# A change to a kernel

A Trainium2 kernel in raw Bass. Each change is traced through the code before it is run; then its result is given, and at the end why.

## The inputs

From the reference program:

~~~python
kernel_name = 'mk_conv_preact_d4_conv_nhwc256_r4_b1da8f'
~~~

The reference program's inputs, by name, type and shape:

~~~text
x: float32 [2, 64, 64, 64]
L0_conv_gcn_weight: float32 [256, 256]
L0_conv_gcn_bias: float32 [256]
L0_conv_gcn_qw: float32 [64, 256]
L0_conv_gcn_qb: float32 [64]
L0_conv_gcn_kw: float32 [64, 256]
L0_conv_gcn_kb: float32 [64]
L0_conv_gcn_vw: float32 [256, 256]
L0_conv_gcn_vb: float32 [256]
L0_conv_qw: float32 [64, 256]
L0_conv_qb: float32 [64]
L0_conv_kw: float32 [64, 256]
L0_conv_kb: float32 [64]
L0_conv_vw: float32 [256, 256]
L0_conv_vb: float32 [256]
L1_conv_W_in: float32 [256, 64]
L1_conv_W_conv: float32 [128, 1, 4]
L1_conv_b_conv: float32 [128]
L1_conv_W_xproj: float32 [36, 128]
L1_conv_W_dt: float32 [128, 4]
L1_conv_b_dt: float32 [128]
L1_conv_A_log: float32 [128, 16]
L1_conv_D_param: float32 [128]
L1_conv_W_out: float32 [64, 128]
L1_conv_gamma: float32 [64]
L1_conv_beta: float32 [64]
L2_conv_t_norm_w: float32 [2, 64]
L2_conv_t_Win: float32 [2, 64, 296]
L2_conv_t_Wconv: float32 [2, 160, 4]
L2_conv_t_bconv: float32 [2, 160]
L2_conv_t_dt_bias: float32 [2, 8]
L2_conv_t_A_log: float32 [2, 8]
L2_conv_t_D: float32 [2, 8]
L2_conv_t_gn_w: float32 [2, 128]
L2_conv_t_Wout: float32 [2, 128, 64]
L2_conv_b_norm_w: float32 [2, 64]
L2_conv_b_Win: float32 [2, 64, 296]
L2_conv_b_Wconv: float32 [2, 160, 4]
L2_conv_b_bconv: float32 [2, 160]
L2_conv_b_dt_bias: float32 [2, 8]
L2_conv_b_A_log: float32 [2, 8]
L2_conv_b_D: float32 [2, 8]
L2_conv_b_gn_w: float32 [2, 128]
L2_conv_b_Wout: float32 [2, 128, 64]
L3_conv_t_norm_w: float32 [2, 64]
L3_conv_t_Win: float32 [2, 64, 296]
L3_conv_t_Wconv: float32 [2, 160, 4]
L3_conv_t_bconv: float32 [2, 160]
L3_conv_t_dt_bias: float32 [2, 8]
L3_conv_t_A_log: float32 [2, 8]
L3_conv_t_D: float32 [2, 8]
L3_conv_t_gn_w: float32 [2, 128]
L3_conv_t_Wout: float32 [2, 128, 64]
L3_conv_b_norm_w: float32 [2, 64]
L3_conv_b_Win: float32 [2, 64, 296]
L3_conv_b_Wconv: float32 [2, 160, 4]
L3_conv_b_bconv: float32 [2, 160]
L3_conv_b_dt_bias: float32 [2, 8]
L3_conv_b_A_log: float32 [2, 8]
L3_conv_b_D: float32 [2, 8]
L3_conv_b_gn_w: float32 [2, 128]
L3_conv_b_Wout: float32 [2, 128, 64]
~~~

## The kernel

This version passes the check below. Parts that the changes do not touch are left out, as marked.

~~~python
from contextlib import ExitStack
import concourse.bass as bass
from concourse import mybir
F32 = mybir.dt.float32
BF16 = mybir.dt.bfloat16
ALU = mybir.AluOpType
ACT = mybir.ActivationFunctionType
AX = mybir.AxisListType
NB, L, CH = 2, 64, 64
P = NB * CH
TOK = L * L
BANK = 512
NCHUNK = TOK // BANK
NGROUP = L // 8
NH, HP, NS = 8, 16, 16
PADL = L + 3
S1 = 16
J1 = 4
NK1 = L // J1
SEQ1 = NB * J1
WORK = 6400
LAST1 = S1 + 2
LN_EXP = "natural_log_exp_and_others"
TANH_EXP = "exp_and_others"
LOG1P = (2.00000000788, 0.666663159351, 0.400248537234, 0.279614188352, 0.281746572615)
CONST_COLS = [("ident", 128), ("mean64", 128), ("pair", 128), ("ssum", 128), ("diag2", 64), ("toward", 64), ("stack", 64),
              ("restart", 512), ("dec_rhs", 512), ("dec_lhs", 128), ("thirds", 3), ("means", 48), ("pick0", 128), ("pick1", 128), ("two", 1), ("mask16", 16), ("maskbc", 16), ("ones", 128), ("eps6", 1), ("eps6x4", 1), ("eps5", 1),
              ("interp", 512), ("wy", 64)]
CALL_COLS = [("wx", 128), ("cxa", 128), ("cxb", 128), ("wbc", 128), ("cbca", 128), ("cbcb", 128),
# ... lines 30 to 35 left out
def width(cols):
    return sum(n for _, n in cols)
def spans(cols):
    at, out = 0, {}
    for name, n in cols:
        out[name] = (at, at + n)
        at += n
    return out
def program(nc, x, consts, pool_sel, state_sel, l0w, l1w, callw, out):
    ctx = ExitStack()
    with ctx:
        sems = {}
        def sb(name, cols):
            return ctx.enter_context(nc.sbuf_tensor(name, [128, cols], F32))[:, :]
        def sg(name):
            if name not in sems:
                sems[name] = ctx.enter_context(nc.semaphore(name))
            return sems[name]
        class Order:
            def __init__(self, eng, name, base=0):
                self.eng, self.name, self.base, self.n = eng, name, base, 0
            def __call__(self, ins):
                self.n += 1
                ins.then_inc(sg(self.name), 1)
                self.eng.wait_ge(sg(self.name), self.base + self.n)
        bank = [ctx.enter_context(nc.psum_tensor(f"bank{i}", [128, BANK], F32))[:, :] for i in range(8)]
        X = sb("X", TOK)
        Y = sb("Y", TOK)
        XP = sb("XP", 1 + L * PADL + 7)
        XN = XP[:, 0:TOK]
        Z2 = sb("Z2", 2 * TOK)
        O = sb("O", TOK)
        SS = sb("SS", TOK)
        SQ = sb("SQ", TOK)
# ... lines 70 to 76 left out
        def C(name, parts=128):
            a, b = Cs[name]
            return cst[0:parts, a:b]
# ... lines 80 to 83 left out
        def group_of(t3, direction, g):
            if direction == 0:
                return t3[:, :, 8 * g:8 * g + 8].rearrange("p i j -> p j i")
            return t3[:, 8 * g:8 * g + 8, :]
        def grid(t):
            return t.rearrange("p (q l) -> p q l", l=L)
        def xn_group(g):
            return XP3[:, 8 * g:8 * g + 8, 3:3 + L]
        NAMES = "MGC"
        kept = nc.dram_tensor("decays_kept", (3, 384, 512), BF16, kind="Internal").ap()
        squares = [O[:, BANK * h:BANK * h + BANK] for h in range(2)]
        gate, grown = O[:, 1024:1536], O[:, 1536:2048]
        SEQS = 8 * PADL
        X2 = [work[:, 1024 * i:1024 * i + 1024] for i in range(2)]
        XS = [[work[:, 2048 + SEQS * (2 * i + b):2048 + SEQS * (2 * i + b + 1)] for b in range(2)] for i in range(2)]
        BB = work[:, 4192:4704]
        LHS = [work[:, 5216 + 512 * i:5728 + 512 * i].bitcast(BF16) for i in range(2)]
        RHS = [SS[:, 2048 * i:2048 * i + 2048].bitcast(BF16) for i in range(2)]
        SPLITS = {name: extra[:, 768 * i:768 * i + 768].bitcast(BF16) for i, name in enumerate(NAMES)}
        SPLIT = {name: [extra[:, 256 * (3 * i + j):256 * (3 * i + j) + 256].bitcast(BF16) for j in range(3)]
                 for i, name in enumerate(NAMES)}
        C2 = extra[:, 2304:2816]
        TX, TBC = SQ[:, 0:512], SQ[:, 512:1024]
        GM = [SQ[:, 1024 + 512 * i:1536 + 512 * i] for i in range(2)]
        MM = [SQ[:, 2048 + 512 * i:2560 + 512 * i] for i in range(3)]
        DK = [SQ[:, 3584:4096], O[:, 2048:2560], O[:, 2560:3072]]
        wide = [4, 5, 7, 0, 1, 6, 3, 2]
        DT, dte, dtr, dty = (O[:, 512 * i:512 * i + 512] for i in range(4))
        dG, dH, dL, dC = (O[:, 2048 + 512 * i:2560 + 512 * i] for i in range(4))
        dM, rest_M, rest_G, rest_C = (SQ[:, 2048 + 512 * i:2560 + 512 * i] for i in range(4))
        token_scale, biased = dC, dL
        source, left_over = {"M": dM, "G": dG, "C": dC}, {"M": rest_M, "G": rest_G, "C": rest_C}
        z_banks = [4, 5, 7, 0, 4, 5, 7, 0, 4, 5, 7, 4, 5, 7, 4, 5]
        def folded(c):
            FW = FW2[c % 2]
            wx = [FW[:, 128 * t:128 * t + 128] for t in range(2)]
            wbc = [FW[:, 256 + 128 * t:384 + 128 * t] for t in range(2)]
            wog = [FW[:, 512 + 128 * h:640 + 128 * h] for h in range(2)]
            bias = [FW[:, 1600 + 64 * i:1664 + 64 * i].bitcast(BF16) for i in range(2)]
            return (wx, wbc, wog, FW[:, 768:1280], FW[:, 1280:1536].bitcast(BF16), bias, FW[:, 1728:1856],
                    small[:, 56 + c % 2:57 + c % 2])
        def weights_dt(c):
            return FW2[c % 2][:, 1856:1904]
        ones_b = FW2[0][:, 1536:1600].bitcast(BF16)
        expA = small[:, 16:17]
        w0, w1 = Y[:, 0:width(L0_COLS)], Y[:, 2320:2320 + width(L1_COLS)]
        assert width(L0_COLS) <= 2320 and 2320 + width(L1_COLS) <= TOK
        poolS, stateS = Z2[:, 0:2048], Z2[:, 2048:2048 + 4096]
        selBC = Z2[:, 6144:8192].bitcast(BF16)
        parts = [work[:, a:a + 256].bitcast(BF16) for a in (2560, 5632)]
        dt1, u1, z1 = ([SQ[:, a:a + 512], work[:, b:b + 512]] for a, b in ((3584, 3584), (2048, 4096), (2560, 4608)))
        rest = work[:, 3072:3584]
        hs = [Z2[:, 512 * i:512 * i + 512] for i in range(4)]
        c_copy = [Z2[:, 2048 + 512 * i:2560 + 512 * i] for i in range(4)]
        hc = [Y[:, 512 * i:512 * i + 512] for i in range(4)]
        st = SQ[:, 0:SEQ1 * PADL].rearrange("p (s l) -> p s l", l=PADL)
        def W0(name, parts=128):
            a, b = W0s[name]
            return w0[0:parts, a:b]
        def W1(name, parts=128):
            a, b = W1s[name]
            return w1[0:parts, a:b]
        x_tok = x.rearrange("b i j c -> b (i j) c")
        out_tok = out.rearrange("b i j c -> b (i j) c")
        Otok = O.rearrange("p (t b c) -> p t b c", b=2, c=64)
        ctx.enter_context(nc.allow_non_contiguous_dma("token-major rows of 64 channels"))
        block = ctx.enter_context(nc.Block())
        def rounds(eng, mod_pre, call, mod_post):
            for m in range(2):
                mod_pre(m)
                for n in range(2):
                    for d in range(2):
                        call(m, n, d, m * 4 + n * 2 + d)
                mod_post(m)
        def every(tau, period, offset, count, last=None):
            if last is not None and tau == last:
                return count - 1
            i, r = divmod(tau - offset, period)
            return i if r == 0 and 0 <= i < count - (last is not None) else None
        LAST, FIRST = L + 6, -9
        def kept_rows(name, g, b):
            return kept[NAMES.index(name), 48 * g + 24 * b:48 * g + 24 * b + 24, :]
        def decay_rows(eng, g, k, name):
            for b in range(NB):
                eng.dma_start(LHS[g % 2][32 * k + 6:32 * k + 30, :].rearrange("p (u b l) -> p u b l", b=2, l=L)[
                    :, :, b, :], kept_rows(name, g, b).rearrange("p (u l) -> p u l", l=L)).then_inc(
                        sg(f"decay_rows{g % 2}"), 16)
        def decay_cols(eng, g, k, name):
            for b in range(NB):
                at = 32 * k + 3 * b
                eng.dma_start(RHS[g % 2][at:at + 3, :].rearrange("j (h n) -> j h n", h=8),
                              kept_rows(name, g, b).rearrange("(h j) n -> j h n", j=3)).then_inc(
                    sg(f"decay_cols{g % 2}"), 16)
        def out_bank(g):
            return 7 if g < NGROUP - 1 else 6
        def z_at(i):
            return slice(TOK * (i % 2) + BANK * (i // 2), TOK * (i % 2) + BANK * (i // 2) + BANK)
        def z_due(tau):
            m, r = divmod(tau, 8)
            return 2 * m + (r == 4) if r in (2, 4) and 0 <= m < 8 else None
        def multiplied_by_dve(u):
            return (u - 1) % 8 in (7, 0, 4)
        def multiplied_until(u):
            return len([w for w in range(u + 1) if multiplied_by_dve(w)])
        def exponents_until(u):
            return u + 1 - multiplied_until(u)
        ABS_DVE = 24
        def taken_by_dve(u):
            return (u - 3) % 8 in (7, 0, 3)
        RH, RC = 4, 4
        def slots_of_states(slot, front):
            for s in range(S1):
                front(s, 0)
            for t in range(-2, NK1 * S1 + 5):
                slot(t)
        def next_front(t):
            return t // S1 + 1 if 0 <= t and t // S1 + 1 < NK1 else None
        def y_value(m, n, d):
            return m * 5 + n * 2 + d + 1
        @block.sync
        def _(sp):
            sp.dma_start(cst, consts).then_inc(sg("constants_loaded"), 16)
            for b in range(NB):
                sp.dma_start(Otok[:, :, b, :], x_tok[b].rearrange("(t p) c -> p t c", p=128)).then_inc(
                    sg("x_loaded"), 16)
            sp.dma_start(w0, l0w).then_inc(sg("stage0_weights_loaded"), 16)
            sp.dma_start(poolS, pool_sel).then_inc(sg("stage0_weights_loaded"), 16)
            sp.dma_start(w1, l1w).then_inc(sg("stage1_weights_loaded"), 16)
            sp.dma_start(stateS, state_sel).then_inc(sg("stage1_weights_loaded"), 16)
            for d in range(2):
                sp.dma_start(raws[d], callw[d]).then_inc(sg(f"block_weights_loaded{d}"), 16)
            def call(m, n, d, c):
                def rows_of_x(g):
                    sp.wait_ge(sg("normed"), c * 8 + g + 1)
                    if g >= 2:
                        sp.wait_ge(sg("x_projected"), c * 16 + 2 * (g - 1))
                        sp.wait_ge(sg("bc_projected"), c * 8 + g - 1)
                    a = SEQS * g
                    for b in range(NB):
                        own, dst = XP[64 * b:64 * b + 64, :], XS[g % 2][b]
                        sp.dma_start(dst[0:64, :], own[:, a + 1:a + 1 + SEQS]).then_inc(sg(f"x_rows{g % 2}"), 16)
                        sp.dma_start(dst[64:128, :], own[:, a:a + SEQS]).then_inc(sg(f"x_rows{g % 2}"), 16)
                def keep(name):
                    sp.wait_ge(sg(f"split_{name}"), c + 1)
                    sp.dma_start(kept[NAMES.index(name)].rearrange("(p j) n -> p (j n)", j=3), SPLITS[name]).then_inc(
                        sg(f"stored_{name}"), 16)
                def rows_of_decay(g):
                    if g >= 2:
                        sp.wait_ge(sg("decay_logs"), c * L + 8 * (g - 1))
                    decay_rows(sp, g, 0, "M")
                    decay_cols(sp, g, 0, "M")
                    decay_cols(sp, g, 1, "G")
                    decay_rows(sp, g, 1, "C")
                rows_of_x(0)
                rows_of_x(1)
                sp.wait_ge(sg("zeroed"), 1)
                keep("M")
# ... lines 241 to 266 left out
        def _(pe):
            mm, tr = nc.tensor.matmul, nc.tensor.transpose
            def groupnorm(g):
                pe.wait_ge(sg("gn_sum"), g + 1)
                mm(bank[7][:, 0:1], C("pair"), small[:, 0:1], start=True, stop=True).then_inc(sg("gn_mean"), 1)
                pe.wait_ge(sg("gn_square"), g + 1)
                mm(bank[7][:, 8:9], C("pair"), small[:, 2:3], start=True, stop=True).then_inc(sg("gn_var"), 1)
            def turn_in():
                pe.wait_ge(sg("constants_loaded"), 16)
                pe.wait_ge(sg("x_loaded"), 32)
                for k in range(8):
                    for t in range(4):
                        a = BANK * k + 128 * t
                        last = tr(bank[k][:, 128 * t:128 * t + 128], O[:, a:a + 128], ident)
                    last.then_inc(sg("in_turned"), 1)
            def turn_out():
                pe.wait_ge(sg("x_final"), 1)
                for k in range(8):
                    for t in range(4):
                        a = BANK * k + 128 * t
                        last = tr(bank[k][:, 128 * t:128 * t + 128], X[:, a:a + 128], ident)
                    last.then_inc(sg("out_in_psum"), 1)
            def stage0():
                def need(name):
                    pe.wait_ge(sg("stage0_dve"), DVE0.index(name) + 1)
                def done(ins):
                    ins.then_inc(sg("stage0_pe"), 1)
# ... lines 294 to 341 left out
                              xpT[:, 128 * hf:128 * hf + 128], start=(hf == 0), stop=(hf == 1))
                done(last)
                need("key")
                done(mm(bank[3][:, 0:16], SQ[0:64, 1728:1856], SQ[0:64, 1712:1728], start=True, stop=True))
                need("e2")
                done(tr(bank[4][0:16, 0:128], SQ[:, 1856:1872], ident))
                for hf in range(2):
                    mm(bank[5][0:16, 0:256], xpos[:, 16 * hf:16 * hf + 16], W0("v")[:, 256 * hf:256 * hf + 256],
                       start=(hf == 0), stop=False)
                done(mm(bank[5][0:16, 0:256], C("ones", 1)[:, 0:16], W0("vb", 1), start=False, stop=True))
                need("val")
                done(mm(bank[6][:, 0:256], SQ[0:16, 1888:2016], SQ[0:16, 2016:2272], start=True, stop=True))
                need("y")
                for hlo in range(4):
                    last = mm(bank[hlo // 2][:, 256 * (hlo % 2):256 * (hlo % 2) + 256],
                              C("interp")[:, 128 * hlo:128 * hlo + 128], SQ[:, 2272:2528], start=True, stop=True)
                done(last)
            def stage1():
                pe.wait_ge(sg("stage1_weights_loaded"), 32)
                xd, yz = SQ[:, 3072:3584], work[:, 1024:1536]
                pe.wait_ge(sg("s1_selectors"), 1)
                def front(s, f):
                    par = f % 2
                    if s == 0:
                        pe.wait_ge(sg("s1_staged"), 4 * f + 4)
                        mm(bank[0], W1("winx_a"), st[:, :, 3:3 + L], start=True, stop=False)
                        mm(bank[0], W1("winx_b"), st[:, :, 1:1 + L], start=False, stop=True).then_inc(
                            sg("s1_front_x"), 1)
                    if s == 4:
                        pe.wait_ge(sg("s1_u"), f + 1)
                        mm(bank[0], W1("wxp"), u1[par], start=True, stop=True).then_inc(sg("s1_dbl"), 1)
                    if s == 5:
                        if f >= 2:
                            pe.wait_ge(sg("s1_stored"), f - 1)
                        mm(bank[1], W1("wz"), st[:, :, 3:3 + L], start=True, stop=True).then_inc(
                            sg("s1_front_z"), 1)
                    if s == 8:
                        pe.wait_ge(sg("s1_xd"), f + 1)
                        pe.wait_ge(sg("s1_z"), f + 1)
                        mm(bank[1], W1("wdt")[96:128, :], xd[96:128, :], start=True, stop=True,
                           tile_position=(96, 0)).then_inc(sg("s1_dtp"), 1)
                def slot(t):
                    k, s = t // S1, t % S1
                    tb, ta = t + 2, t - 3
                    if tb < NK1 * S1:
                        part = parts[(tb // S1) % 2][0:96, :]
                        if tb % S1 == 0:
                            pe.wait_ge(sg("s1_split"), tb // S1 + 1)
                            pe.wait_ge(sg("s1_split_mid"), tb // S1 + 1)
                        if tb >= 2:
                            pe.wait_ge(sg("s1_dbu"), tb - 1)
                        one = 128 * (tb % S1)
                        mm(bank[4 + tb % 2], selBC[0:96, one:one + 128], part, start=True, stop=True).then_inc(
                            sg("s1_B"), 1)
                        if tb >= 1:
                            pe.wait_ge(sg("s1_c_copied"), tb)
                        mm(bank[6], selBC[0:96, 2048 + one:2176 + one], part, start=True, stop=True).then_inc(
                            sg("s1_C"), 1)
                    if next_front(t) is not None:
                        front(s, next_front(t))
                    if 0 <= ta < NK1 * S1:
                        pe.wait_ge(sg("s1_hc"), ta + 1)
                        if ta % S1 == 0 and ta >= S1:
                            pe.wait_ge(sg("s1_total"), ta // S1)
                        mm(bank[7], ident, hc[ta % 4], start=(ta % S1 == 0), stop=(ta % S1 == S1 - 1),
                           skip_group_check=True).then_inc(sg("s1_acc"), 1)
                    if k >= 1 and s == 4:
                        pe.wait_ge(sg("s1_gated"), k)
                        for b in range(NB):
                            last = mm(bank[1][64 * b:64 * b + 64, 0:256], W1("wout"), yz[:, 256 * b:256 * b + 256],
                                      start=True, stop=True)
                        last.then_inc(sg("s1_out"), 1)
                slots_of_states(slot, front)
                pe.wait_ge(sg("s1_stored"), NK1)
                for ch in range(NCHUNK):
                    mm(bank[ch], C("mean64"), O[:, BANK * ch:BANK * ch + BANK], start=True,
                       stop=True).then_inc(sg("ln_mean"), 1)
                for ch in range(NCHUNK):
                    pe.wait_ge(sg("ln_square"), ch + 1)
                    mm(bank[ch], C("mean64"), SQ[:, BANK * ch:BANK * ch + BANK], start=True,
                       stop=True).then_inc(sg("ln_var"), 1)
            def call(m, n, d, c):
                raw = raws[d]
                def W(name):
                    a, b = Ws[name]
                    return raw[:, a:b]
                (wxa, wxb), wbc, wog, Dhalf, bias_x, _, _, _ = folded(c)
                pe.wait_ge(sg("folded"), c + 1)
                pe.wait_ge(sg("y_ready"), y_value(m, n, d))
                order8 = (0, 2, 4, 6, 1, 3, 5, 7)
                for g in order8:
                    j, x_ = 32 * (g // 2), g % 2
                    mm(bank[2][j:j + 32, :], weights_dt(c)[:, 16 - 16 * x_:48 - 16 * x_], group_of(Y3, d, g),
                       start=(x_ == 0), stop=(x_ == 1), tile_position=(0, j), skip_group_check=True)
                for g in order8:
                    j, x_ = 32 * (g // 2), g % 2
                    pe.wait_ge(sg(f"squared{x_}"), c * 4 + g // 2 + 1)
                    last = mm(bank[3][j:j + 32, :], C("means")[:, 16 - 16 * x_:48 - 16 * x_],
                              SQ[:, BANK * g:BANK * g + BANK], start=(x_ == 0), stop=(x_ == 1),
                              tile_position=(0, j), skip_group_check=True)
# ... lines 442 to 450 left out
                def z(i):
                    pe.wait_ge(sg("normed"), c * NCHUNK + max(i // 2 + 1, min(i + 1, 4)))
                    earlier = [w for w in range(i) if z_banks[w] == z_banks[i]]
                    if earlier:
                        pe.wait_ge(sg("z_copied"), c * 16 + earlier[-1] + 1)
                    mm(bank[z_banks[i]], W(f"wz{i % 2}"), xn_group(i // 2), start=True, stop=True).then_inc(
                        sg("z_psum"), 1)
# ... lines 458 to 485 left out
                def scores(g):
                    pe.wait_ge(sg("bc_ready"), c * 8 + g + 1)
                    for u in range(8):
                        for b in range(NB):
                            h, a = slice(32 * b, 32 * b + 32), slice(64 * u, 64 * u + 64)
                            last = mm(bank[6][64 * b:64 * b + 64, a], BB[h, a], C2[h, a], start=True, stop=True,
                                      tile_position=(32 * b, 64 * b), skip_group_check=True)
                    last.then_inc(sg("scored"), 1)
                def decay_matmul(u, k):
                    r = (u // 8) % 2
                    a = L * (u % 8)
                    h = slice(32 * k, 32 * k + 32)
                    cols = RHS[r].rearrange("p (h n) -> p h n", h=8)[:, :, a:a + L]
                    return mm(bank[u % 3], LHS[r][h, 2 * a:2 * a + 128], cols[h, :, :], start=(k == 0), stop=(k == 1),
                              tile_position=(32 * k, 0), skip_group_check=True)
# ... lines 501 to 512 left out
                def decay_logs(u):
                    by = [w for w in range(u + 1) if taken_by_dve(w) == taken_by_dve(u)]
                    pe.wait_ge(sg(("abs_by_act", "abs_by_dve")[taken_by_dve(u)]),
                               c * (L - ABS_DVE, ABS_DVE)[taken_by_dve(u)] + len(by))
                    decay_matmul(u, 1).then_inc(sg("decay_logs"), 1)
# ... lines 518 to 580 left out
            stage0()
            groupnorm(1)
            stage1()
            rounds(pe, lambda m: groupnorm(m + 2), call, lambda m: None)
            turn_out()
        @block.scalar
        def _(act):
            A = nc.scalar.activation
            def groupnorm(g):
                act.wait_ge(sg("gn_centre"), g + 1)
                A(SQ, X, ACT.Square, bias=small[:, 1:2], accum_out=small[:, 2:3]).then_inc(sg("gn_square"), 1)
                act.wait_ge(sg("gn_var"), g + 1)
                A(small[:, 3:4], bank[7][:, 8:9], ACT.Ln, bias=C("eps5")).then_inc(sg("gn_log"), 1)
                act.wait_ge(sg("gn_log"), g + 1)
                A(small[:, 4:5], small[:, 3:4], ACT.Exp, scale=-0.5).then_inc(sg("gn_scale"), 1)
            def softplus_exp(prefix, v, e, r, base, bias):
                act.wait_ge(sg(prefix + "_added"), base + 1)
                A(e, v, ACT.Abs, bias=bias).then_inc(sg(prefix + "_abs"), 1)
                act.wait_ge(sg(prefix + "_abs"), base + 1)
                A(e, e, ACT.Exp, scale=-1.0).then_inc(sg(prefix + "_e"), 1)
                act.wait_ge(sg(prefix + "_e"), base + 1)
                A(r, e, ACT.Ln, bias=C("two")).then_inc(sg(prefix + "_log"), 1)
                act.wait_ge(sg(prefix + "_log"), base + 1)
                A(r, r, ACT.Exp, scale=-1.0).then_inc(sg(prefix + "_exp"), 1)
            act.wait_ge(sg("constants_loaded"), 16)
            for k in range(1, 8, 2):
                act.wait_ge(sg("in_turned"), k + 1)
                A(X[:, BANK * k:BANK * k + BANK], bank[k], ACT.Copy).then_inc(sg("x_placed"), 1)
            groupnorm(0)
            act.wait_ge(sg("stage0_dve"), DVE0.index("neg") + 1)
            A(SQ[0:16, 1344:1360], SQ[0:16, 1344:1360], ACT.Exp, bias=small[0:16, 9:10],
              accum_out=small[0:16, 10:11]).then_inc(sg("stage0_act"), 1)
            act.wait_ge(sg("stage0_dve"), DVE0.index("neg2") + 1)
            A(SQ[:, 1856:1872], SQ[:, 1856:1872], ACT.Exp, bias=small[:, 13:14],
              accum_out=small[:, 14:15]).then_inc(sg("stage0_act"), 1)
            groupnorm(1)
            act.wait_ge(sg("stage1_weights_loaded"), 32)
            negA, hb = small[:, 32:48], small[:, 48:49]
            act.wait_ge(sg("s1_alog"), 1)
            A(negA, negA, ACT.Exp).then_inc(sg("s1_expA"), 1)
            act.wait_ge(sg("s1_consts"), 1)
            vv, t, xd = SQ[:, 1024:1536], SQ[:, 1536:2048], SQ[:, 3072:3584]
            w0_, w1_ = SS[:, 0:512], SS[:, 512:1024]
            dA = [bank[2 + i].rearrange("p (s l) -> p s l", l=L) for i in range(2)]
            def stage(f, tp, b):
                cols = XN3[:, :, f * J1:f * J1 + J1].rearrange("p i j -> p j i")
                A(st[64 * tp:64 * tp + 64, J1 * b:J1 * b + J1, 3 + tp:3 + L],
                  cols[64 * b:64 * b + 64, :, 0:L - tp], ACT.Copy).then_inc(sg("s1_staged"), 1)
            def front(s, f):
                par = f % 2
                if s == 1:
                    act.wait_ge(sg("s1_front_x"), f + 1)
                    A(t, bank[0], ACT.Tanh, bias=hb, scale=0.5).then_inc(sg("s1_tanh_x"), 1)
                if s == 2:
                    act.wait_ge(sg("s1_tanh_x"), f + 1)
                    A(bank[0], bank[0], ACT.Identity, bias=hb, scale=0.5).then_inc(sg("s1_half_x"), 1)
                if s == 5:
                    act.wait_ge(sg("s1_dbl"), f + 1)
                    A(xd[96:128, :], bank[0][96:128, :], ACT.Copy).then_inc(sg("s1_xd"), 1)
                    A(parts[par][0:96, :], bank[0][0:96, :], ACT.Copy).then_inc(sg("s1_split_high"), 1)
                if s == 6:
                    act.wait_ge(sg("s1_front_z"), f + 1)
                    A(w0_, bank[1], ACT.Tanh, scale=0.5).then_inc(sg("s1_tanh_z"), 1)
                if s == 7:
                    act.wait_ge(sg("s1_rest"), f + 1)
                    A(parts[par][0:64, :], rest[0:64, :], ACT.Copy).then_inc(sg("s1_split_mid"), 1)
                if s in (8, 12, 14, 15) and f + 1 < NK1:
                    i = (8, 12, 14, 15).index(s)
                    stage(f + 1, i // 2, i % 2)
                if s == 9:
                    nc.scalar.preload_act_table_set(LN_EXP)
                    act.wait_ge(sg("s1_dtp"), f + 1)
                    A(dt1[par], bank[1], ACT.Identity, bias=W1("bdt")).then_inc(sg("s1dt_added"), 1)
                if s == 10:
                    act.wait_ge(sg("s1dt_added"), f + 1)
                    A(w0_, dt1[par], ACT.Abs).then_inc(sg("s1dt_abs"), 1)
                    act.wait_ge(sg("s1dt_abs"), f + 1)
                    A(w0_, w0_, ACT.Exp, scale=-1.0).then_inc(sg("s1dt_e"), 1)
                if s == 11:
                    act.wait_ge(sg("s1dt_e"), f + 1)
                    A(w1_, w0_, ACT.Ln, bias=C("two")).then_inc(sg("s1dt_log"), 1)
                    act.wait_ge(sg("s1dt_log"), f + 1)
                    A(bank[0], w1_, ACT.Exp, scale=-1.0).then_inc(sg("s1dt_exp"), 1)
                if s == 13:
                    act.wait_ge(sg("s1dt_ratio"), f + 1)
                    A(bank[1], bank[0], ACT.Square).then_inc(sg("s1dt_square"), 1)
            def slot(t_):
                k, s = t_ // S1, t_ % S1
                te = t_ + 2
                if te < NK1 * S1:
                    act.wait_ge(sg("s1_C"), te + 1)
                    if te >= 4:
                        act.wait_ge(sg("s1_hc"), te - 3)
                    A(c_copy[te % 4], bank[6], ACT.Copy).then_inc(sg("s1_c_copied"), 1)
                    if te % S1 == 0:
                        act.wait_ge(sg("s1dt_ready"), te // S1 + 1)
                    if te >= 2:
                        act.wait_ge(sg("s1_h"), te - 1)
                    A(dA[te % 2][:, :, 1:L], dt1[(te // S1) % 2].rearrange("p (s l) -> p s l", l=L)[:, :, 1:L],
                      ACT.Exp, scale=negA[:, te % S1:te % S1 + 1]).then_inc(sg("s1_dA"), 1)
                if next_front(t_) is not None:
                    front(s, next_front(t_))
                if k >= 1 and s == 4:
                    act.wait_ge(sg("s1_out"), k)
                    A(O3[:, :, (k - 1) * J1:k * J1].rearrange("p i j -> p j i"),
                      bank[1][:, 0:256].rearrange("p (j i) -> p j i", i=L), ACT.Copy).then_inc(sg("s1_stored"), 1)
            for i in range(4):
                stage(0, i // 2, i % 2)
            slots_of_states(slot, front)
            chunks = [slice(BANK * ch, BANK * ch + BANK) for ch in range(NCHUNK)]
            for ch, at in enumerate(chunks):
                act.wait_ge(sg("ln_centred"), ch + 1)
                A(SQ[:, at], O[:, at], ACT.Square).then_inc(sg("ln_square"), 1)
            for ch, at in enumerate(chunks):
                act.wait_ge(sg("ln_var"), ch + 1)
                A(SS[:, at], bank[ch], ACT.Ln, bias=C("eps5")).then_inc(sg("ln_log"), 1)
                act.wait_ge(sg("ln_log"), ch + 1)
                A(SS[:, at], SS[:, at], ACT.Exp, scale=-0.5).then_inc(sg("ln_scale"), 1)
            def call(m, n, d, c):
                raw = raws[d]
                def W(name):
                    a, b = Ws[name]
                    return raw[:, a:b]
                if c == 0:
                    nc.scalar.preload_act_table_set(LN_EXP)
                act.wait_ge(sg(f"block_weights_loaded{d}"), (m * 2 + n) * 16 + 16)
                A(expA, W("alog"), ACT.Exp).then_inc(sg("expA_ready"), 1)
                act.wait_ge(sg("y_ready"), y_value(m, n, d))
                for g in range(0, NGROUP, 2):
                    A(grid(SQ[:, BANK * g:BANK * g + BANK]), group_of(Y3, d, g), ACT.Square).then_inc(
                        sg("squared0"), 1)
                act.wait_ge(sg("norm_ms"), c + 1)
                A(token_scale, bank[3], ACT.Ln, bias=C("eps6")).then_inc(sg("norm_log"), 1)
                act.wait_ge(sg("norm_log"), c + 1)
                A(token_scale, token_scale, ACT.Exp, scale=-0.5).then_inc(sg("norm_scale"), 1)
                softplus_exp("dt", DT, dte, dtr, c, W("bdt"))
                def copy_z(i):
                    act.wait_ge(sg("z_psum"), c * 16 + i + 1)
                    A(Z2[:, z_at(i)], bank[z_banks[i]], ACT.Copy).then_inc(sg("z_copied"), 1)
                def round_high(name):
                    act.wait_ge(sg(f"source_{name}"), c + 1)
                    A(SPLIT[name][0], source[name], ACT.Copy).then_inc(sg(f"high_{name}"), 1)
                def round_mid(name):
                    act.wait_ge(sg(f"rest_{name}"), c + 1)
                    A(SPLIT[name][1], left_over[name], ACT.Copy).then_inc(sg(f"mid_{name}"), 1)
                for i in range(6):
                    copy_z(i)
# ... lines 728 to 737 left out
                def tanh_x(k):
                    act.wait_ge(sg("x_projected"), c * 16 + k + 1)
                    if k >= 1:
                        act.wait_ge(sg("x_ready"), c * 16 + k)
                    A(TX, bank[3], ACT.Tanh, scale=0.5).then_inc(sg("x_tanh"), 1)
                def tanh_bc(g):
                    act.wait_ge(sg("bc_projected"), c * 8 + g + 1)
                    if g >= 1:
                        act.wait_ge(sg("bc_ready"), c * 8 + g)
                    A(TBC, bank[6], ACT.Tanh, bias=hbbc, scale=0.5).then_inc(sg("bc_tanh"), 1)
                    act.wait_ge(sg("bc_tanh"), c * 8 + g + 1)
                    A(bank[6], bank[6], ACT.Identity, bias=W("bbc")).then_inc(sg("bc_biased"), 1)
# ... lines 750 to 805 left out
            for k in range(1, 8, 2):
                act.wait_ge(sg("out_in_psum"), k + 1)
                A(O[:, BANK * k:BANK * k + BANK], bank[k], ACT.Copy).then_inc(sg("out_turned"), 1)
        @block.gpsimd
        def _(pool):
            g = nc.gpsimd
            pool.wait_ge(sg("constants_loaded"), 16)
            for t_ in range(NK1 * S1):
                pool.wait_ge(sg("s1_h"), t_ + 1)
                pool.wait_ge(sg("s1_c_copied"), t_ + 1)
                if t_ >= 4:
                    pool.wait_ge(sg("s1_acc"), t_ - 3)
                g.tensor_tensor(hc[t_ % 4], hs[t_ % 4], c_copy[t_ % 4], ALU.mult).then_inc(sg("s1_hc"), 1)
            pool.wait_ge(sg("s1_out"), NK1)
            g.memset(XP, 0.0)
            g.memset(X2[0], 0.0)
# ... lines 822 to 851 left out
        def _(dve):
# ... lines 853 to 857 left out
            def groupnorm(g, dst, ready):
                v.tensor_reduce(small[:, 0:1], X, AX.X, ALU.add).then_inc(sg("gn_sum"), 1)
                dve.wait_ge(sg("gn_mean"), g + 1)
                v.tensor_scalar(small[:, 1:2], bank[7][:, 0:1], -1.0, None, ALU.mult).then_inc(sg("gn_centre"), 1)
                dve.wait_ge(sg("gn_scale"), g + 1)
                v.tensor_scalar(dst, X, small[:, 1:2], small[:, 4:5], ALU.add, ALU.mult).then_inc(sg(ready), 1)
            groupnorm(0, XN, "xn0")
            n0 = [0]
            def done(ins, name):
                assert DVE0[n0[0]] == name
                n0[0] += 1
                ins.then_inc(sg("stage0_dve"), 1)
            def pe_did(name):
                dve.wait_ge(sg("stage0_pe"), PE0.index(name) + 1)
            def did(name):
                dve.wait_ge(sg("stage0_dve"), DVE0.index(name) + 1)
# ... lines 874 to 912 left out
            pe_did("query")
            done(v.tensor_scalar(SQ[0:64, 1712:1728], bank[1][0:64, 0:16], W0("qb", 64), None, ALU.add), "query")
            pe_did("key")
            done(v.tensor_scalar(SQ[0:64, 1728:1856], bank[2][0:64, 0:128], W0("kb", 64), None, ALU.add), "key")
            pe_did("at")
            softmax(SQ[:, 1856:1872], bank[3][:, 0:16], C("maskbc"), 12, ("at", "neg2", "e2", "exp2"))
            pe_did("atT")
            done(v.tensor_copy(SQ[0:16, 1888:2016], bank[4][0:16, 0:128]), "atT")
            pe_did("val")
            done(v.tensor_copy(SQ[0:16, 2016:2272], bank[5][0:16, 0:256]), "val")
            pe_did("y")
            done(v.tensor_copy(SQ[:, 2272:2528], bank[6][:, 0:256]), "y")
            pe_did("z")
            Z = SS[:, 0:1024].rearrange("p (i h) -> p i h", h=16)
            D = SS[:, 1024:2048].rearrange("p (i h) -> p i h", h=16)
            Zv = SS[:, 0:1024].rearrange("p (n h) -> p n h", h=4)
            for hlo in range(4):
                last = v.tensor_copy(Zv[:, :, hlo], bank[hlo // 2][:, 256 * (hlo % 2):256 * (hlo % 2) + 256])
            done(last, "z")
            did("z")
            order(v.tensor_tensor(D[:, :, 0:15], Z[:, :, 1:16], Z[:, :, 0:15], ALU.subtract))
            up = O3[:, :, 0:63].rearrange("p i (a r) -> p i a r", a=3)
            wy = C("wy")[:, 0:63].rearrange("p (a r) -> p a r", a=3)
            D5 = D[:, :, 0:15].rearrange("p i (a k) -> p i a k", a=3)
            Z5 = Z[:, :, 0:15].rearrange("p i (a k) -> p i a k", a=3)
            dve.wait_ge(sg("in_turned"), 8)
            for k in range(5):
                rs = [r for r in range(21) if 5 * r // 21 == k]
                a, b = rs[0], rs[-1] + 1
                for ph in range(3):
                    d_ = D5[:, :, ph, k].unsqueeze(2).broadcast_to([128, L, b - a])
                    z_ = Z5[:, :, ph, k].unsqueeze(2).broadcast_to([128, L, b - a])
                    w_ = wy[:, ph, a:b].unsqueeze(1).broadcast_to([128, L, b - a])
                    order(v.tensor_tensor(up[:, :, ph, a:b], d_, w_, ALU.mult))
                    order(v.tensor_tensor(up[:, :, ph, a:b], up[:, :, ph, a:b], z_, ALU.add))
            order(v.tensor_copy(O3[:, :, 63:64], Z[:, :, 15:16]))
            order(v.tensor_tensor(X, X, O, ALU.add))
            groupnorm(1, XN, "xn1")
            dve.wait_ge(sg("xn1"), 1)
            dve.wait_ge(sg("stage1_weights_loaded"), 32)
            negA, hb = small[:, 32:48], small[:, 48:49]
            vv, t, total = SQ[:, 1024:1536], SQ[:, 1536:2048], work[:, 0:512]
            w0_, w1_, w2_, dtu = (SS[:, 512 * i:512 * i + 512] for i in range(4))
            dbu = [SS[:, 3072 + 512 * i:3584 + 512 * i] for i in range(2)]
            yz = work[:, 1024:1536]
            order = Order(dve, "s1_setup")
            v.tensor_scalar(negA, W1("alog"), 80.0, None, ALU.min).then_inc(sg("s1_alog"), 1)
            dve.wait_ge(sg("s1_expA"), 1)
            order(v.tensor_scalar(negA, negA, -1.0, None, ALU.mult))
            order(v.tensor_tensor(W1("winx_b"), W1("winx_a"), W1("wcb"), ALU.mult))
            order(v.tensor_tensor(W1("winx_a"), W1("winx_a"), W1("wca"), ALU.mult))
            v.tensor_copy(selBC, stateS).then_inc(sg("s1_selectors"), 1)
            v.memset(SQ[:, 0:SEQ1 * PADL], 0.0)
            v.memset(bank[2], 0.0)
            v.memset(bank[3], 0.0).then_inc(sg("s1_cleared"), 1)
            order(v.tensor_scalar(hb, W1("bconv"), 0.5, None, ALU.mult))
            v.tensor_scalar(small[:, 49:50], hb, 1.0, None, ALU.mult).then_inc(sg("s1_consts"), 1)
            def softplus(k, x, e, r, y, order):
                if k == 0:
                    order(v.tensor_tensor(r, r, e, ALU.mult))
                elif k == 1:
                    order(v.tensor_tensor(y, r, r, ALU.mult))
                elif k == 2:
                    order(v.tensor_scalar(e, y, LOG1P[4], None, ALU.mult))
                elif k < 6:
                    order(v.scalar_tensor_tensor(e, e, LOG1P[6 - k], y, ALU.add, ALU.mult))
                elif k == 6:
                    order(v.scalar_tensor_tensor(e, e, LOG1P[0], r, ALU.add, ALU.mult))
                else:
                    order(v.scalar_tensor_tensor(x, x, 0.0, e, ALU.max, ALU.add))
            def front(s, f):
                par = f % 2
                if s == 3:
                    dve.wait_ge(sg("s1_half_x"), f + 1)
                    v.scalar_tensor_tensor(u1[par], t, 1.0, bank[0], ALU.add, ALU.mult).then_inc(sg("s1_u"), 1)
                if s == 7:
                    dve.wait_ge(sg("s1_tanh_z"), f + 1)
                    v.scalar_tensor_tensor(z1[par], w0_, 1.0, bank[1], ALU.add, ALU.mult).then_inc(sg("s1_z"), 1)
                if s == 6:
                    dve.wait_ge(sg("s1_split_high"), f + 1)
                    v.tensor_tensor(rest[0:64, :], bank[0][0:64, :], parts[par][0:64, :], ALU.subtract).then_inc(
                        sg("s1_rest"), 1)
                if s == 8:
                    dve.wait_ge(sg("s1_split_mid"), f + 1)
                    v.tensor_tensor(parts[par][0:32, :], rest[0:32, :], parts[par][0:32, :], ALU.subtract).then_inc(
                        sg("s1_split"), 1)
                if s == 12:
                    dve.wait_ge(sg("s1dt_exp"), f + 1)
                    v.tensor_tensor(bank[0], bank[0], w0_, ALU.mult).then_inc(sg("s1dt_ratio"), 1)
                order = Order(dve, "s1_order", f * 6 + (2 if s == 15 else 0))
                if s == 14:
                    dve.wait_ge(sg("s1dt_square"), f + 1)
                    softplus(2, dt1[par], w0_, bank[0], bank[1], order)
                    softplus(3, dt1[par], w0_, bank[0], bank[1], order)
                if s == 15:
                    softplus(4, dt1[par], w0_, bank[0], bank[1], order)
                    softplus(5, dt1[par], w0_, bank[0], bank[1], order)
                    order(v.scalar_tensor_tensor(bank[1], w0_, LOG1P[0], bank[0], ALU.add, ALU.mult))
                    order(v.scalar_tensor_tensor(dt1[par], dt1[par], 0.0, bank[1], ALU.max, ALU.add))
                    v.tensor_tensor(dtu, dt1[par], u1[par], ALU.mult).then_inc(sg("s1dt_ready"), 1)
            def weigh(t_):
                dve.wait_ge(sg("s1_B"), t_ + 1)
                if t_ >= 2:
                    dve.wait_ge(sg("s1_h"), t_ - 1)
                if t_ % S1 == 0:
                    dve.wait_ge(sg("s1dt_ready"), t_ // S1 + 1)
                v.tensor_tensor(dbu[t_ % 2], dtu, bank[4 + t_ % 2], ALU.mult).then_inc(sg("s1_dbu"), 1)
            def scan(t_):
                dve.wait_ge(sg("s1_dbu"), t_ + 1)
                dve.wait_ge(sg("s1_dA"), t_ + 1)
                if t_ >= 4:
                    dve.wait_ge(sg("s1_hc"), t_ - 3)
                v.tensor_tensor_scan(hs[t_ % 4], bank[2 + t_ % 2], dbu[t_ % 2], 0.0, ALU.mult, ALU.add).then_inc(
                    sg("s1_h"), 1)
            def read_out(k):
                dve.wait_ge(sg("s1_acc"), k * S1 + S1)
                if k + 1 < NK1:
                    dve.wait_ge(sg("s1dt_ready"), k + 2)
                v.scalar_tensor_tensor(bank[1], u1[k % 2], W1("dp"), bank[7], ALU.mult, ALU.add).then_inc(
                    sg("s1_total"), 1)
                dve.wait_ge(sg("s1_total"), k + 1)
                v.scalar_tensor_tensor(yz, bank[1], 0.5, z1[k % 2], ALU.mult, ALU.mult).then_inc(sg("s1_gated"), 1)
            def slot(t_):
                k, s = t_ // S1, t_ % S1
                if t_ == -1:
                    weigh(0)
                if 0 <= t_ < NK1 * S1:
                    if s != S1 - 1:
                        weigh(t_ + 1)
                    scan(t_)
                    if k >= 1 and s == 3:
                        read_out(k - 1)
                    if next_front(t_) is not None:
                        front(s, next_front(t_))
                    if s == S1 - 1 and t_ + 1 < NK1 * S1:
                        weigh(t_ + 1)
                if t_ == NK1 * S1 + 3:
                    read_out(k - 1)
            slots_of_states(slot, front)
            chunks = [slice(BANK * ch, BANK * ch + BANK) for ch in range(NCHUNK)]
            for ch, at in enumerate(chunks):
                dve.wait_ge(sg("ln_mean"), ch + 1)
                v.tensor_tensor(O[:, at], O[:, at], bank[ch], ALU.subtract).then_inc(sg("ln_centred"), 1)
            dve.wait_ge(sg("ln_centred"), NCHUNK)
            order = Order(dve, "ln_order")
            for ch, at in enumerate(chunks):
                dve.wait_ge(sg("ln_scale"), ch + 1)
                order(v.scalar_tensor_tensor(O[:, at], O[:, at], W1("gamma"), SS[:, at], ALU.mult, ALU.mult))
                order(v.scalar_tensor_tensor(X[:, at], O[:, at], W1("beta"), X[:, at], ALU.add, ALU.add))
            v.memset(small[:, 59:60], 0.0).then_inc(sg("ln_done"), 1)
            def fold(c, piece):
                def W(name):
                    a, b = Ws[name]
                    return raws[c % 2][:, a:b]
                wx, wbc, wog, Dhalf, bias_x, (bias_hi, bias_mid), bias_rest, hbbc = folded(c)
                bx, third = W("bx")[0:32, :], [C("thirds")[0:32, j:j + 1] for j in range(3)]
# ... lines 1069 to 1105 left out
                def W(name):
                    a, b = Ws[name]
                    return raw[:, a:b]
# ... lines 1109 to 1118 left out
                def normalise(g):
                    dve.wait_ge(sg("norm_wide"), c * NCHUNK + (g + 1))
                    v.scalar_tensor_tensor(xn_group(g), group_of(Y3, d, g), W("nw"), grid(bank[wide[g]]), ALU.mult,
                                           ALU.mult).then_inc(sg("normed"), 1)
                for g in range(4):
                    normalise(g)
                def fold_ahead(*pieces):
                    for piece in pieces:
                        if c + 1 < 8:
                            fold(c + 1, piece)
# ... lines 1129 to 1140 left out
                def take_high(name):
                    dve.wait_ge(sg(f"high_{name}"), c + 1)
                    v.tensor_tensor(left_over[name], source[name], SPLIT[name][0], ALU.subtract).then_inc(
                        sg(f"rest_{name}"), 1)
                def take_mid(name):
                    dve.wait_ge(sg(f"mid_{name}"), c + 1)
                    v.tensor_tensor(SPLIT[name][2], left_over[name], SPLIT[name][1], ALU.subtract).then_inc(
                        sg(f"split_{name}"), 1)
# ... lines 1149 to 1171 left out
                def gate_z(i):
                    dve.wait_ge(sg("z_tanh"), c * 16 + (i + 1))
                    v.scalar_tensor_tensor(Z2[:, z_at(i)], bank[7], 1.0, Z2[:, z_at(i)], ALU.add, ALU.mult).then_inc(
                        sg("z_ready"), 1)
                def gate_b(g):
                    dve.wait_ge(sg("bc_biased"), c * 8 + g + 1)
                    if g >= 1:
                        dve.wait_ge(sg("scored"), c * 8 + g)
                    v.scalar_tensor_tensor(BB[0:64, :], TBC[0:64, :], 1.0, bank[6][0:64, :], ALU.add, ALU.mult)
                def gate_c(g):
                    v.scalar_tensor_tensor(C2[0:64, :], TBC[64:128, :], 1.0, bank[6][64:128, :], ALU.add,
                                           ALU.mult).then_inc(sg("bc_ready"), 1)
                def scale_scores(g):
                    dve.wait_ge(sg("scored"), c * 8 + g + 1)
                    if g >= 2:
                        dve.wait_ge(sg("mixed"), c * L + 8 * (g - 1))
                    v.tensor_tensor(grid(GM[g % 2]), grid(bank[6]), C("diag2").unsqueeze(1).broadcast_to([128, 8, L]),
                                    ALU.mult).then_inc(sg("gm_ready"), 1)
                def gate_y(k):
                    dve.wait_ge(sg("y_psum"), c * L + 4 * k + 4)
                    dve.wait_ge(sg("z_ready"), c * 16 + 2 * (k // 2) + 2)
                    z = Z2.rearrange("p (h n) -> p h n", h=2)[:, :, 256 * k:256 * k + 256]
                    v.tensor_tensor(z, bank[4 + k % 2].rearrange("p (h n) -> p h n", h=2), z, ALU.mult).then_inc(
                        sg("gated"), 1)
                def scale_out(g):
                    dve.wait_ge(sg("out_psum"), c * 8 + g + 1)
                    dve.wait_ge(sg("gate_scale"), c * 8 + g + 1)
                    if g >= 1:
                        dve.wait_ge(sg("grown"), c * 8 + g)
                    v.tensor_tensor(grown, bank[out_bank(g)], gate, ALU.mult).then_inc(sg("scaled"), 1)
                def grow(g):
                    dve.wait_ge(sg("scaled"), c * 8 + g + 1)
                    yq = group_of(Y3, d, g)
                    v.tensor_tensor(yq, yq, grid(grown), ALU.add).then_inc(sg("grown"), 1)
                def gate_bc(g):
                    gate_b(g)
                    gate_c(g)
# ... lines 1209 to 1246 left out
            def entry(m):
                groupnorm(m + 2, Y, "y_ready")
            def leave(m):
                v.tensor_tensor(X, X, Y, ALU.add).then_inc(sg("x_added"), 1)
                dve.wait_ge(sg("x_added"), m + 1)
# ... lines 1252 to 1329 left out
def _halves(wt):
    import numpy as np
    return np.concatenate([wt[0:128], wt[128:256]], axis=1)
# ... lines 1333 to 1363 left out
def _block(norm_w, Win, Wconv, bconv, dt_bias, A_log, D, gn_w, Wout):
# ... lines 1365 to 1368 left out
    def pair(k0, k1, row):
        return np.concatenate([np.broadcast_to(row[k0], (64, row.shape[1])),
                               np.broadcast_to(row[k1], (64, row.shape[1]))])
# ... lines 1372 to 1393 left out
    g["wdt"], g["bdt"] = wdt.reshape(128, 48), np.tile(dt_bias, 16)
    g["alog"], g["dh"] = np.tile(A_log, 16), np.broadcast_to(D, (128, 8))
# ... lines 1396 to 1399 left out
def kernel(**inputs):
# ... lines 1401 to 1415 left out
    args = [nc.dram_tensor(k, v.shape, mybir.dt.float32, kind="ExternalInput").ap() for k, v in arrays.items()]
    out = nc.dram_tensor("out", (2, 64, 64, 64), mybir.dt.float32, kind="ExternalOutput").ap()
# ... lines 1418 to 1421 left out
~~~

## The check

Each version is built for the chip and then run in the instruction-level simulator with its race detector on. The run must end, and the outputs must be finite and agree with the reference within bounds. A version can fail by a data race, a semaphore race, a deadlock, NaN or inf, wrong values, a read of memory that it has not written, or a refusal by the build. The simulator fills memory that was never written with NaN and refuses most reads of bytes that still belong to an earlier tile.

## Change 1, to the kernel above

~~~diff
--- before.py
+++ after.py
@@ -136,6 +136,7 @@
         hs = [Z2[:, 512 * i:512 * i + 512] for i in range(4)]
         c_copy = [Z2[:, 2048 + 512 * i:2560 + 512 * i] for i in range(4)]
         hc = [Y[:, 512 * i:512 * i + 512] for i in range(4)]
+        decay1 = [SS[:, 3072 + 512 * i:3584 + 512 * i] for i in range(2)]
         st = SQ[:, 0:SEQ1 * PADL].rearrange("p (s l) -> p s l", l=PADL)
         def W0(name, parts=128):
             a, b = W0s[name]
@@ -190,11 +191,11 @@
         ABS_DVE = 24
         def taken_by_dve(u):
             return (u - 3) % 8 in (7, 0, 3)
-        RH, RC = 4, 4
+        B_BANKS, C_BANKS = (4, 5, 2), (6, 3)
         def slots_of_states(slot, front):
             for s in range(S1):
                 front(s, 0)
-            for t in range(-2, NK1 * S1 + 5):
+            for t in range(-3, NK1 * S1 + 5):
                 slot(t)
         def next_front(t):
             return t // S1 + 1 if 0 <= t and t // S1 + 1 < NK1 else None
@@ -382,20 +383,20 @@
                            tile_position=(96, 0)).then_inc(sg("s1_dtp"), 1)
                 def slot(t):
                     k, s = t // S1, t % S1
-                    tb, ta = t + 2, t - 3
+                    tb, ta = t + 3, t - 3
                     if tb < NK1 * S1:
                         part = parts[(tb // S1) % 2][0:96, :]
                         if tb % S1 == 0:
                             pe.wait_ge(sg("s1_split"), tb // S1 + 1)
                             pe.wait_ge(sg("s1_split_mid"), tb // S1 + 1)
+                        if tb >= 3:
+                            pe.wait_ge(sg("s1_h"), tb - 2)
+                        one = 128 * (tb % S1)
+                        mm(bank[B_BANKS[tb % 3]], selBC[0:96, one:one + 128], part, start=True, stop=True).then_inc(
+                            sg("s1_B"), 1)
                         if tb >= 2:
-                            pe.wait_ge(sg("s1_dbu"), tb - 1)
-                        one = 128 * (tb % S1)
-                        mm(bank[4 + tb % 2], selBC[0:96, one:one + 128], part, start=True, stop=True).then_inc(
-                            sg("s1_B"), 1)
-                        if tb >= 1:
-                            pe.wait_ge(sg("s1_c_copied"), tb)
-                        mm(bank[6], selBC[0:96, 2048 + one:2176 + one], part, start=True, stop=True).then_inc(
+                            pe.wait_ge(sg("s1_c_copied"), tb - 1)
+                        mm(bank[C_BANKS[tb % 2]], selBC[0:96, 2048 + one:2176 + one], part, start=True, stop=True).then_inc(
                             sg("s1_C"), 1)
                     if next_front(t) is not None:
                         front(s, next_front(t))
@@ -621,7 +622,7 @@
             act.wait_ge(sg("s1_consts"), 1)
             vv, t, xd = SQ[:, 1024:1536], SQ[:, 1536:2048], SQ[:, 3072:3584]
             w0_, w1_ = SS[:, 0:512], SS[:, 512:1024]
-            dA = [bank[2 + i].rearrange("p (s l) -> p s l", l=L) for i in range(2)]
+            dA = [decay1[i].rearrange("p (s l) -> p s l", l=L) for i in range(2)]
             def stage(f, tp, b):
                 cols = XN3[:, :, f * J1:f * J1 + J1].rearrange("p i j -> p j i")
                 A(st[64 * tp:64 * tp + 64, J1 * b:J1 * b + J1, 3 + tp:3 + L],
@@ -671,7 +672,7 @@
                     act.wait_ge(sg("s1_C"), te + 1)
                     if te >= 4:
                         act.wait_ge(sg("s1_hc"), te - 3)
-                    A(c_copy[te % 4], bank[6], ACT.Copy).then_inc(sg("s1_c_copied"), 1)
+                    A(c_copy[te % 4], bank[C_BANKS[te % 2]], ACT.Copy).then_inc(sg("s1_c_copied"), 1)
                     if te % S1 == 0:
                         act.wait_ge(sg("s1dt_ready"), te // S1 + 1)
                     if te >= 2:
@@ -953,7 +954,6 @@
             negA, hb = small[:, 32:48], small[:, 48:49]
             vv, t, total = SQ[:, 1024:1536], SQ[:, 1536:2048], work[:, 0:512]
             w0_, w1_, w2_, dtu = (SS[:, 512 * i:512 * i + 512] for i in range(4))
-            dbu = [SS[:, 3072 + 512 * i:3584 + 512 * i] for i in range(2)]
             yz = work[:, 1024:1536]
             order = Order(dve, "s1_setup")
             v.tensor_scalar(negA, W1("alog"), 80.0, None, ALU.min).then_inc(sg("s1_alog"), 1)
@@ -963,8 +963,8 @@
             order(v.tensor_tensor(W1("winx_a"), W1("winx_a"), W1("wca"), ALU.mult))
             v.tensor_copy(selBC, stateS).then_inc(sg("s1_selectors"), 1)
             v.memset(SQ[:, 0:SEQ1 * PADL], 0.0)
-            v.memset(bank[2], 0.0)
-            v.memset(bank[3], 0.0).then_inc(sg("s1_cleared"), 1)
+            v.memset(decay1[0], 0.0)
+            v.memset(decay1[1], 0.0).then_inc(sg("s1_cleared"), 1)
             order(v.tensor_scalar(hb, W1("bconv"), 0.5, None, ALU.mult))
             v.tensor_scalar(small[:, 49:50], hb, 1.0, None, ALU.mult).then_inc(sg("s1_consts"), 1)
             def softplus(k, x, e, r, y, order):
@@ -1012,17 +1012,15 @@
                     v.tensor_tensor(dtu, dt1[par], u1[par], ALU.mult).then_inc(sg("s1dt_ready"), 1)
             def weigh(t_):
                 dve.wait_ge(sg("s1_B"), t_ + 1)
-                if t_ >= 2:
-                    dve.wait_ge(sg("s1_h"), t_ - 1)
                 if t_ % S1 == 0:
                     dve.wait_ge(sg("s1dt_ready"), t_ // S1 + 1)
-                v.tensor_tensor(dbu[t_ % 2], dtu, bank[4 + t_ % 2], ALU.mult).then_inc(sg("s1_dbu"), 1)
+                v.tensor_tensor(bank[B_BANKS[t_ % 3]], dtu, bank[B_BANKS[t_ % 3]], ALU.mult).then_inc(sg("s1_dbu"), 1)
             def scan(t_):
                 dve.wait_ge(sg("s1_dbu"), t_ + 1)
                 dve.wait_ge(sg("s1_dA"), t_ + 1)
                 if t_ >= 4:
                     dve.wait_ge(sg("s1_hc"), t_ - 3)
-                v.tensor_tensor_scan(hs[t_ % 4], bank[2 + t_ % 2], dbu[t_ % 2], 0.0, ALU.mult, ALU.add).then_inc(
+                v.tensor_tensor_scan(hs[t_ % 4], decay1[t_ % 2], bank[B_BANKS[t_ % 3]], 0.0, ALU.mult, ALU.add).then_inc(
                     sg("s1_h"), 1)
             def read_out(k):
                 dve.wait_ge(sg("s1_acc"), k * S1 + S1)
~~~

### Trace

1. The hunks, in order.
   - `decay1` is added: two 512-column views of SS, columns 3072:3584 and 3584:4096.
   - `RH, RC` becomes `B_BANKS = (4, 5, 2)` and `C_BANKS = (6, 3)`. `slots_of_states` starts at `-3` instead of `-2`, for every engine that calls it.
   - PE `slot`: `tb = t + 3`. B goes to three banks after a wait on `s1_h` (tb-2), and C goes to two banks after `s1_c_copied` (tb-1).
   - ACT: `dA` views `decay1`, and the C copy reads `bank[C_BANKS[te % 2]]`.
   - DVE: `dbu` is gone, and the memsets move from banks 2 and 3 to `decay1`. `weigh` multiplies in place in the B bank and loses its `s1_h` wait. `scan` reads `decay1` and the B bank.

2. SS space. In stage 1, SS holds `w0_`, `w1_`, `w2_` and `dtu` in columns 0:2048, and `dbu` held 3072:4096. With `dbu` gone, `decay1` takes the same bytes. Its column 0 of each 64-column row is never written by `dA[...][:, :, 1:L]`, and `v.memset(decay1[i], 0.0)` supplies it. Allocation does not grow.

3. Operand legality. `weigh` reads dtu (SBUF) and one PSUM bank, and writes fp32 PSUM. `scan` reads decay1 (SBUF) and one PSUM bank. The Trainium skill's PSUM page allows at most one PSUM tensor input to a VectorE instruction, and requires 4-byte writes. Both hold. In `weigh` output and input are the same addresses elementwise, so no shifted overlap arises.

4. B bank rotation. Could PE overwrite a bank before its scan has read it?
   - tb=0,1,2 use banks 4, 5, 2 with no `s1_h` wait.
   - tb=3 reuses bank 4 and waits `s1_h` >= 1, which is scan(0).
   - tb=20 uses bank 2 and waits `s1_h` >= 18, which is scan(17), the last user of bank 2.
   - tb=255 waits `s1_h` >= 253, scan(252), bank 4. NK1*S1 is 16*16 = 256.
   
   The wait `pe.wait_ge(sg("s1_h"), tb - 2)` closes this.

5. Does the deeper lookahead form a cycle? At slot t, PE waits for scan(t). That scan needs B(t), issued at slot t-3, and dA(t), issued by ACT at its slot t-2. DVE issues `scan(t_)` before `front(s, ...)`, so it does not wait there for the PE front of slot t. PE also needs `s1_c_copied` >= t+2, the copy for index t+1, issued by ACT at slot t-1. At a group boundary, t=13, tb=16, PE waits `s1_split` >= 2, which DVE increments in front s=8 of the same group. No cycle appears.

6. The new first trip, t=-3, on each engine.
   - PE: tb=0, the intended first B and C.
   - DVE: `t_ == -1` is false and `0 <= t_` is false, so nothing is issued.
   - ACT: the unchanged lines are `te = t_ + 2` and `if te < NK1 * S1:`. Here te = -1, and -1 < 256 is true. There is no `0 <= te` guard.
   
   Before the change the first ACT trip was t=-2 with te=0, so no guard was needed. Does anything else suppress te=-1? `slots_of_states(slot, front)` calls `slot(t)` for every t, so nothing does.

7. What ACT executes at te=-1. `act.wait_ge(sg("s1_C"), te + 1)` waits for 0 and passes at once. `te >= 4` is false. Then `A(c_copy[te % 4], bank[C_BANKS[te % 2]], ACT.Copy)` reads `bank[C_BANKS[1]]` = bank 3 into `c_copy[3]`, and raises `s1_c_copied` to 1. Next `te % S1` is 15, so the `s1dt_ready` wait is skipped, and `te >= 2` is false. The Exp then reads `dt1[(-1) % 2]` = `work[:, 3584:4096]` with `negA[:, 15:16]`, writes `decay1[1]`, and raises `s1_dA` to 1.

8. Is the bank 3 read ordered with PE? At PE slot -2, tb=1 and the C matmul writes `bank[C_BANKS[1]]` = bank 3. For tb=1 neither `tb >= 3` nor `tb >= 2` holds, so PE takes no wait on ACT or DVE there. PE is past `front(s, 0)`, whose last dependency is s=8. ACT reaches te=-1 after its front s=13, which waits `s1dt_ratio`. That DVE step at s=12 precedes `weigh(0)`, the first DVE wait on `s1_B`. ACT's own wait is for `s1_C` >= 0. No chain joins the two, in either direction. TensorE writing and ScalarE reading one bank and the same quadrants is unordered: a data race and a possible bank collision.

9. The shifted counts. `s1_dA` reads n+1 after n real decays. `scan(0)` does `dve.wait_ge(sg("s1_dA"), 1)`, met by the te=-1 Exp. The real te=0 Exp into `decay1[0]` follows, so DVE reads `decay1[0]` with nothing ordering it after that write. A middle trip behaves the same: scan(20) waits 21, reached by te=19, while te=20 writes `decay1[0]`. At the end, scan(255) waits 256, reached by te=254. Every scan races its own decay.

10. GpSimd has the same shift. For `t_=0` it waits `s1_c_copied` >= 1, met by the bogus copy, so it may read `c_copy[0]` while ACT writes it. PE at tb=2 waits `s1_c_copied` >= 1, also met by the bogus copy, and writes bank 6 while the real te=0 copy may be reading it.

11. Could another failure come first? `dt1[1]` is first written, in the printed lines, by front f=1 at s=9, well after te=-1. If the omitted stage0 never wrote `work[:, 3584:4096]`, the Exp reads unwritten bytes. The stage0 lines that would decide this are left out. That Exp comes after the unordered bank 3 copy on the same queue, so the race is likely met earlier, and it needs no unseen line. Wrong values or NaN from stale decays are further consequences. Deadlock does not follow, since the counts run ahead rather than behind.

12. Weighing. The bank rotation, operands and lookahead hold, but the start at -3 gives ACT one unguarded extra trip with te=-1. First met is the unordered ACT read of bank 3 against the PE write for tb=1. The races of each scan with its decay and each GpSimd product with its copy follow, on every schedule in terms of missing order. An unwritten read of `dt1[1]` is possible and ranks second. The forecast is a data race.

Verdict before the run: it fails with a data race (chance of passing: 3 in 100).

### Result

The version failed with a data race.

~~~text
PsumBankConflict: PSUM bank conflict (core 0): Activation READ(bank3) and the earlier PE WRITE(bank3) both use PSUM bank 3, partitions 0-31, and nothing orders them: the earlier instruction is PE instruction #105 and engine Activation is only synchronized with PE instructions through #101.
Prior Instruction I-1250 :  PE Matmult out=[dt.float32@bank3_set:[[512, 128], [1, 512]]] in=[dt.bfloat16@work_set+5120:[[12800, 96], [1, 512]], dt.bfloat16@Z2_set+14464:[[16384, 96], [1, 128]]] start_tensor_calc=True stop_tensor_calc=True tile_size=(128, 128) tile_position=(0, 0)  update:S[s1_C]++1
Current Instruction I-18086 : ACT Activation wait:S[s1_C]>=0 out=[dt.float32@Z2_set+3584:[[8192, 128], [1, 512]]] in=[dt.float32@bank3_set:[[512, 128], [1, 512]], 0, 1, 0] func=ActivationFunctionType.Copy  update:S[s1_c_copied]++1
~~~

## Trying a fix

Steps 6 to 8 found it: at `t_` = -3 ACT has `te` = -1 and no guard, so its Copy with `s1_C`>=0 reads bank3 unordered with PE's `s1_C` matmul. Guarding `te` also restores the counts of steps 9 and 10.

~~~diff
--- before.py
+++ after.py
@@ -669,5 +669,5 @@
                 k, s = t_ // S1, t_ % S1
                 te = t_ + 2
-                if te < NK1 * S1:
+                if 0 <= te < NK1 * S1:
                     act.wait_ge(sg("s1_C"), te + 1)
                     if te >= 4:
~~~

With the guard, ACT issues 256 copies and 256 decays, starting at index 0, so `s1_c_copied` and `s1_dA` again count real work. PE reuses a C bank after the copy two back, and a B bank after the scan three back. PE and DVE need no guard at -3. The remaining risk is a fault the first one hid: in the in-place weighing, the moved decay buffer, or a left-out user of those columns. Recounted waits show no cycle. Chance of passing: 90 in 100.

The patched version passed the check.

The run confirms the guard cures the fault: the extra copy and decay no longer execute, and `s1_c_copied` and `s1_dA` count from index 0 again (not run on a chip). No wait is added, and the three B banks, two C banks and the PE lookahead all stay. The printed code shows no other place to mend: PE starts at tb = 0, and DVE has its own lower guards. The hunks ran together, so none is proven alone.

## Why change 1 failed

A slot loop shared by several engines must issue work on each of them only for valid indices; a guard may discard the others. The old start at -2 was the sole lower bound on ACT's `te`, since its offset is 2.

The Trainium skill's PSUM page says a TensorE write and a ScalarE read overlapping in one bank and quadrant raise `PSUM_COLLISION`. The advanced counts separately let scan(0) read `decay1[0]` before its Exp is done, by the code.

The trace in hindsight. The trace's forecast was right. Steps 6 to 8 decided it, and the patched version passed on a lower guard alone.

Step 9 is false in "A middle trip behaves the same" and "Every scan races its own decay". ACT issues the Exp of te = 20 at slot 18, before `s1_half_x` of f = 2. DVE waits for that in `front` at slot 19, before scan(20), so that pair is ordered. scan(0) and scan(255) do lack order. Step 12 repeats the error with "each scan" and "each GpSimd product"; product 20 follows scan(20).

Step 11 rested partly on omitted stage0 lines. The runs leave its doubt about `dt1[1]` open, because the patched version no longer issues that Exp.

To carry over. When a shared slot loop is given an earlier start for one engine's deeper lookahead, run the new first trip on every engine that calls it. Check each derived index for a lower guard, since a negative one can pass its wait at zero and shift semaphore counts.
